# A change to a kernel

A Trainium2 kernel in raw Bass. Each change is traced through the code before it is run; then its result is given, and at the end why.

## The inputs

From the reference program:

~~~python
kernel_name = 'mk_gnn_ffn_d1_gnn_r8_d35bf4'
~~~

The reference program's inputs, by name, type and shape:

~~~text
x: float32 [6250, 256]
src: int32 [100000]
dst: int32 [100000]
edge_weight: float32 [100000]
L0_gnn_W: float32 [256, 256]
L0_gnn_b: float32 [256]
L0_gnn_W1: float32 [256, 256]
L0_gnn_b1: float32 [256]
L0_gnn_W2: float32 [256, 256]
L0_gnn_b2: float32 [256]
L0_ffn_router_w: float32 [8, 256]
L0_ffn_w1: float32 [8, 256, 256]
L0_ffn_b1: float32 [8, 256]
L0_ffn_w2: float32 [8, 256, 256]
L0_ffn_b2: float32 [8, 256]
~~~

## The kernel

This version passes the check below. Parts that the changes do not touch are left out, as marked.

~~~python
import concourse.bass as bass
from concourse import mybir
from contextlib import ExitStack
NODES, D, EDGES, EXPERTS = 6250, 256, 100000, 8
P = 128
KD = D // P
TILE = 125
TILES = NODES // TILE
PAIRS = TILES // 2
BLOCK = 8
COLS = -(-EDGES // (P * BLOCK)) * BLOCK
BLOCKS = COLS // BLOCK
FULL = EDGES // COLS
REST = EDGES - FULL * COLS
GROUP = 4
SHIFT = 9
# ... lines 17 to 31 stand in the diff
    out_v = out.rearrange("(t p) d -> p t d", p=TILE)
    table_v = xw_table.rearrange("(t p) d -> p t d", p=TILE)
    record_rows = records.rearrange("p (t r) -> (p t) r", r=3)
    ctx = ExitStack()
    with ctx:
        def sb(name, shape, dt=f32):
            return ctx.enter_context(nc.sbuf_tensor(name, shape, dt))
        def sem(name):
            return ctx.enter_context(nc.semaphore(name))
# ... lines 41 to 61 stand in the diff
        src_f = sb("src_f", [P, COLS])
        tile_f = sb("tile_f", [P, COLS])
        tile_i = src_i
        row_f = sb("row_f", [P, COLS])
        rec = sb("rec", [P, 2, BLOCK, 3])
        slot = sb("slot", [P, COLS], i32)
        hot = sb("hot", [P, 2, BLOCK + 1, TILES], bf16)
        slot_now = sb("slot_now", [P, 2, BLOCK], i32)
        index = sb("index", [P, RING, GROUP], i32)
        counts = sb("counts", [P, TILES])
# ... lines 72 to 77 left out
        total_i = sb("total_i", [P, 1], i32)
        start = sb("start", [P, TILES])
        pos_f = sb("pos_f", [P, BLOCK])
        pos_i = sb("pos_i", [P, BLOCK], i32)
        lane_i = sb("lane_i", [P, BLOCK], i32)
        at_i = sb("at_i", [P, BLOCK], i32)
        deg = sb("deg", [TILE, TILES])
        positive = sb("positive", [TILE, TILES])
        dinv = sb("dinv", [TILE, TILES])
        w_sb = sb("w_sb", [P, KD, D])
# ... lines 88 to 95 stand in the diff
        b1_col = sb("b1_col", [P, KD])
        b2_bc = sb("b2_bc", [TILE, D])
# ... lines 98 to 110 stand in the diff
        stats = sb("stats", [TILE, 2, 6])
        moments = sb("moments", [TILE, 2, 2])
# ... lines 113 to 121 stand in the diff
        esum = sb("esum", [TILE, 2])
        probs = sb("probs", [TILE, 2, EXPERTS])
        best = sb("best", [TILE, 2, 8])
        best_at = sb("best_at", [TILE, 2, 8], u32)
        best_f = sb("best_f", [TILE, 2, 8])
        two = sb("two", [TILE, 2])
        share = sb("share", [TILE, 2, 2])
        second = sb("second", [TILE, 2, EXPERTS])
# ... lines 130 to 145 stand in the diff
            return ps[:, 0:KD * 2 * TILE].rearrange("p (k n) -> p k n", k=KD)
        def nodes(ps):
            return ps[0:TILE, :].rearrange("p (s d) -> p s d", s=2)
        s_const = sem("s_const")
# ... lines 150 to 153 left out
        s_weights = sem("s_weights")
        s_chain = sem("s_chain")
        s_settle, s_settle_pool = sem("s_settle"), sem("s_settle_pool")
        s_hotc = sem("s_hotc")
        s_counted = sem("s_counted")
# ... lines 159 to 167 left out
        s_scat = [sem(f"s_scat{u}") for u in range(2)]
# ... lines 169 to 171 left out
        s_xnt = sem("s_xnt")
        s_xnts = sem("s_xnts")
        s_xwp = sem("s_xwp")
        s_xw = sem("s_xw")
        s_table = sem("s_table")
        s_meta = sem("s_meta")
        s_rows = [sem(f"s_rows{u}") for u in range(GROUP)]
        s_sel = sem("s_sel")
        s_used = sem("s_used")
        s_sum = sem("s_sum")
        s_h7 = sem("s_h7")
        s_h7t, s_h7ts = sem("s_h7t"), sem("s_h7ts")
# ... lines 184 to 186 left out
        s_achain = sem("s_achain")
        s_bchain = sem("s_bchain")
        s_tok, s_tokt, s_tokn, s_tokc = sem("s_tok"), sem("s_tokt"), sem("s_tokn"), sem("s_tokc")
# ... lines 190 to 199 stand in the diff
            sp.wait_ge(s_pad, 3)
            lots = [(0, FULL // 16 * 16, COLS), (FULL // 16 * 16, FULL, COLS), (FULL, FULL + 1, REST)]
            for arr, tile, s in ((src, src_i, s_src), (edge_weight, weight, s_wt), (dst, dst_i, s_dst)):
                for lo, hi, n in lots:
                    sp.dma_start(tile[lo:hi, 0:n],
                                 arr[lo * COLS:(hi - 1) * COLS + n].rearrange("(p c) -> p c", c=n)).then_inc(s, 16)
# ... lines 206 to 211 stand in the diff
            sp.dma_start(w1_sb[:, :, :], gnn_w1.rearrange("(k p) d -> p k d", p=P)).then_inc(s_weights, 16)
            sp.dma_start(w2_sb[:, :, :], gnn_w2.rearrange("(k p) d -> p k d", p=P)).then_inc(s_weights, 16)
# ... lines 214 to 221 stand in the diff
            with nc.allow_non_contiguous_dma(reason="bias columns"):
# ... lines 223 to 241 stand in the diff
        @block.gpsimd
        def _(pool):
            pool.memset(meta[:, :, :], 0.0).then_inc(s_zero, 1)
            pool.iota(tile_ids[:, :], [[1, TILES]], base=0, channel_multiplier=0,
                      allow_small_or_imprecise_dtypes=True).then_inc(s_const, 1)
            pool.iota(row_ids[:, :], [[1, TILE]], base=0, channel_multiplier=0,
                      allow_small_or_imprecise_dtypes=True).then_inc(s_const, 1)
            pool.iota(expert_ids[:, :], [[1, EXPERTS]], base=0, channel_multiplier=0,
                      allow_small_or_imprecise_dtypes=True).then_inc(s_const, 1)
# ... lines 251 to 259 stand in the diff
                               base=0, pattern=[[1, P]], channel_multiplier=-1).then_inc(s_const, 1)
            pool.wait_ge(s_fill, 16)
            with pool.Fori(0, BLOCKS // 2) as i:
                for u in range(2):
                    k = i * 2 + u
                    pool.wait_ge(s_now, k * 4 + 4)
                    pool.sem_inc(s_settle_pool, 1)
                    for c in range(BLOCK):
                        pool.indirect_dma_start(
                            out=record_rows,
                            in_=rec[:, u, c, :],
# ... lines 271 to 291 stand in the diff
                def __init__(self, s, base=0):
                    self.s, self.base, self.n = s, base, 0
                def settle(self):
                    dve.sem_inc(s_settle, 1)
                def link(self, ins):
                    self.n += 1
                    ins.then_inc(self.s, 1)
                    dve.wait_ge(self.s, self.base + self.n)
            V = nc.vector
            ch = Chain(s_chain)
            lo_p = FULL // 32 * 32
            V.memset(src_i[lo_p:P, REST:COLS], NODES - 1).then_inc(s_pad, 1)
            V.memset(dst_i[lo_p:P, REST:COLS], 0).then_inc(s_pad, 1)
            V.memset(weight[lo_p:P, REST:COLS], 0.0).then_inc(s_pad, 1)
            dve.wait_ge(s_src, 48)
            ch.link(V.tensor_copy(src_f[:, :], src_i[:, :]))
            ch.link(V.tensor_scalar(tile_i[:, :], src_f[:, :], 1.0 / TILE, 0.001, ALU.mult, ALU.add))
            ch.link(V.tensor_copy(tile_f[:, :], tile_i[:, :]))
            ch.link(V.scalar_tensor_tensor(out=row_f[:, :], in0=tile_f[:, :], scalar=-float(TILE), in1=src_f[:, :],
                                           op0=ALU.mult, op1=ALU.add))
            ch.link(V.tensor_scalar(src_f[:, :], row_f[:, :], 0.0, None, ALU.is_lt))
            ch.link(V.tensor_tensor(tile_f[:, :], tile_f[:, :], src_f[:, :], ALU.subtract))
# ... lines 314 to 329 stand in the diff
            ch.link(V.tensor_copy(groups_f[:, :], groups_i[:, :]))
            ch.link(V.memset(start[:, :], 1.0))
            ch.link(V.tensor_tensor_scan(cum[:, :], start[:, :], groups_f[:, :], 0.0, ALU.mult, ALU.add))
            ch.link(V.tensor_tensor(first_f[:, :], cum[:, :], groups_f[:, :], ALU.subtract))
            ch.link(V.tensor_scalar(total_i[:, :], cum[:, TILES - 1:TILES], float(RING - 1), None, ALU.add))
            ch.link(V.tensor_scalar(total_i[:, :], total_i[:, :], RING.bit_length() - 1, None, ALU.arith_shift_right))
            ch.link(V.tensor_copy(end_i[:, :], cum[:, :]))
            ch.link(V.tensor_copy(first_i[:, :], first_f[:, :]))
            dve.sem_inc(s_base, 1)
            ch.link(V.tensor_scalar(start[:, :], first_f[:, :], float(1 << SHIFT), None, ALU.mult))
            dve.wait_ge(s_wt, 48)
            PER_BLOCK = 7
            def one_hots(u, cols):
                V.tensor_tensor(hot[:, u, 0:BLOCK, :], tile_f[:, cols].unsqueeze(2).to_broadcast([P, BLOCK, TILES]),
                                tile_ids[:, :].unsqueeze(1).to_broadcast([P, BLOCK, TILES]), ALU.is_equal).then_inc(s_hot, 1)
                V.tensor_tensor(row_hot[:, u, :, :], row_f[:, cols].unsqueeze(2).to_broadcast([P, BLOCK, TILE]),
                                row_ids[:, :].unsqueeze(1).to_broadcast([P, BLOCK, TILE]), ALU.is_equal).then_inc(s_hot, 1)
            def weigh(k, u, cols):
                dve.wait_ge(s_hot, k * 3 + 2)
                V.tensor_tensor(hot_w[:, u, :, :], hot[:, u, 0:BLOCK, :],
                                weight[:, cols].unsqueeze(2).to_broadcast([P, BLOCK, TILES]), ALU.mult).then_inc(s_hot, 1)
            def slots(k, u, cols):
                rc = Chain(s_rchain, k * PER_BLOCK)
                dve.wait_ge(s_ranked, k + 1)
                rc.link(V.tensor_tensor(ranks[:, :, :], ps_rank[u][:, 0:BLOCK, :],
# ... lines 355 to 361 left out
                V.scalar_tensor_tensor(out=slot[:, cols], in0=lane_i[:, :], scalar=float(SLOT_TILES), in1=at_i[:, :],
                                       op0=ALU.mult, op1=ALU.add).then_inc(s_slot, 1)
# ... lines 364 to 387 left out
            dve.wait_ge(s_degd, BLOCKS + 3)
            ch.link(V.tensor_scalar(deg[:, :], ps_deg, 1.0, None, ALU.add))
            ch.link(V.tensor_scalar(positive[:, :], deg[:, :], 0.0, None, ALU.is_gt))
            ch.link(V.tensor_scalar(deg[:, :], deg[:, :], 1e-30, None, ALU.max))
            inverse_root(ch, dinv[:, :], deg[:, :], root_t[:, :])
            ch.link(V.tensor_tensor(dinv[:, :], dinv[:, :], positive[:, :], ALU.mult))
            def layer_norm(chain, of, to, last):
# ... lines 395 to 401 left out
                chain.link(V.tensor_scalar(var[:, :], moments[:, :, 1], EPS, None, ALU.add))
                inverse_root(chain, rstd[:, :], var[:, :], root_t[:, 0:2])
                for s in range(2):
                    last(V.tensor_scalar(to[:, s, :], of[:, s, :], moments[:, s, 0:1], rstd[:, s:s + 1],
                                         ALU.subtract, ALU.mult))
            with dve.Fori(0, PAIRS) as i:
                for s in range(2):
                    V.bn_stats(stats_all[:, ds(i * 2 + s, 1), :].rearrange("p t c -> p (t c)"),
                               xw[:, ds(i * 2 + s, 1), :].rearrange("p t d -> p (t d)")).then_inc(s_stats, 1)
            dve.wait_ge(s_stats, TILES)
            ch.settle()
            for t in range(TILES):
                V.bn_aggr(moments_all[:, t, :], stats_all[:, t, :]).then_inc(s_stats, 1)
# ... lines 415 to 422 stand in the diff
                                    rstd_all[:, ds(i * 2 + s, 1)], ALU.subtract, ALU.mult).then_inc(s_xn, 1)
                dve.wait_ge(s_xnt, i + 1)
                V.tensor_copy(xn_t[:, :, :], halves(ps_tp)).then_inc(s_xnts, 1)
                dve.wait_ge(s_xwp, i + 1)
# ... lines 427 to 434 stand in the diff
                        if u % 2 == 0:
                            dve.wait_ge(s_used, k * GROUP + u + 2 + (RING - 1) * GROUP)
                        V.tensor_scalar(select[:, u, :], row_ids[:, :],
                                        meta[:, ds(k * GROUP + u, 1), 1:2].rearrange("p t r -> p (t r)"),
                                        meta[:, ds(k * GROUP + u, 1), 2:3].rearrange("p t r -> p (t r)"),
                                        ALU.is_equal, ALU.mult).then_inc(s_sel, 1)
            selectors(0, 1)
            def both(v, n):
                return v.unsqueeze(2).to_broadcast([TILE, 2, n])
# ... lines 444 to 460 stand in the diff
                    begin = dve.value_load(first_i[0:1, ds(pair * 2, 1)], min_val=0, max_val=GROUPS - 3)
                    end = dve.value_load(end_i[0:1, ds(pair * 2 + 1, 1)], min_val=2, max_val=GROUPS - 2)
                    selectors(begin + 1, end + 1)
                    dve.wait_ge(s_sum, pair * 2 + 2)
# ... lines 465 to 472 stand in the diff
                    A.link(V.tensor_tensor(x1[:, :, :], nodes(ps_o2), x_in[:, :, :], ALU.add))
# ... lines 474 to 487 stand in the diff
                    A.link(V.reciprocal(esum[:, :], esum[:, :]))
                    A.link(V.tensor_tensor(probs[:, :, :], expo[:, :, :], both(esum[:, :], EXPERTS), ALU.mult))
# ... lines 490 to 496 left out
                    A.link(V.tensor_tensor(two[:, :], best[:, :, 0], best[:, :, 1], ALU.add))
                    A.link(V.tensor_scalar(two[:, :], two[:, :], 1e-12, None, ALU.max))
                    A.link(V.reciprocal(two[:, :], two[:, :]))
                    A.link(V.tensor_tensor(share[:, :, :], best[:, :, 0:2], both(two[:, :], 2), ALU.mult))
                    for s in range(2):
                        A.link(V.tensor_scalar(second[:, s, :], expert_ids[0:TILE, :], best_f[:, s, 1:2], share[:, s, 1:2],
                                               ALU.is_equal, ALU.mult))
                    for s in range(2):
                        A.link(V.tensor_scalar(comb_new[:, s, :], expert_ids[0:TILE, :], best_f[:, s, 0:1], share[:, s, 0:1],
# ... lines 506 to 520 stand in the diff
                if not last:
                    A.link(V.tensor_copy(comb[:, :, :], comb_new[:, :, :]))
                    assert A.n == A_LINKS, A.n
            A_LINKS = 39
            body(0, True, False)
            with dve.Fori(1, PAIRS) as pair:
                body(pair, False, False)
            body(PAIRS, False, True)
# ... lines 529 to 543 stand in the diff
                    k = i * 2 + u
                    pe.wait_ge(s_hot, k * 3 + 1)
                    T.matmul(ps_rank[u], before[:, :], hot[:, u, :, :], start=True, stop=False)
                    for c in range(BLOCK):
                        last = T.matmul(ps_rank[u][:, c + 1:BLOCK + 1, :], ones[:, :],
                                        hot[:, u, c:c + 1, :].to_broadcast([P, BLOCK - c, TILES]), start=False, stop=c == BLOCK - 1)
                    last.then_inc(s_ranked, 1)
                    pe.wait_ge(s_hot, k * 3 + 3)
                    for c in range(BLOCK):
                        last = T.matmul(ps_deg, row_hot[:, u, c, :], hot_w[:, u, c, :], start=False, stop=False)
                    last.then_inc(s_degd, 1)
            T.matmul(ps_deg, zeros[:, 0:TILE], zeros[:, 0:TILES], start=False, stop=True).then_inc(s_degd, 1)
            def transposes(of, s_of, base, per_tile=True):
                for s in range(2):
                    pe.wait_ge(s_of, base + s + 1)
                    for kd in range(KD):
                        last = T.transpose(halves(ps_tp)[:, kd, s * TILE:(s + 1) * TILE], of[:, s, kd * P:(kd + 1) * P],
                                           ident[0:TILE, 0:TILE])
                return last
            def by_nodes(ps, lhs, rhs):
                for s in range(2):
                    for kd in range(KD):
                        last = T.matmul(nodes(ps)[:, s, :], lhs[:, kd, s * TILE:(s + 1) * TILE], rhs[:, kd, :],
                                        start=kd == 0, stop=kd == KD - 1)
                return last
            def by_features(ps, lhs, rhs):
                for f in range(KD):
                    for kd in range(KD):
                        last = T.matmul(halves(ps)[:, f, :], lhs[:, kd, f * P:(f + 1) * P], rhs[:, kd, :],
                                        start=kd == 0, stop=kd == KD - 1)
# ... lines 574 to 590 stand in the diff
                    ring = (k % RING) * GROUP
                    for u in range(GROUP):
                        pe.wait_ge(s_rows[u], k * 16 + 16)
# ... lines 594 to 642 stand in the diff
                if not last:
                    pe.wait_ge(s_tokn, pair + 1)
                    pe.wait_ge(s_x1, pair + 1)
                    for s in range(2):
                        for kd in range(KD):
                            done = T.matmul(ps_o2[0:TILE, s * EXPERTS:(s + 1) * EXPERTS],
# ... lines 649 to 669 stand in the diff
                body(pair, False, False)
            body(PAIRS, False, True)
        @block.scalar
        def _(act):
            S = nc.scalar
# ... lines 675 to 689 stand in the diff
                def gelu(e):
# ... lines 691 to 706 stand in the diff
                        S.activation(r1_t[:, f, :], halves(ps_m1)[:, f, :], ACT.Relu, bias=b1_col[:, f:f + 1]).then_inc(s_r1, 1)
                gelu(2)
                gelu(3)
                gelu(4)
                if not last:
                    act.wait_ge(s_tokt, pair + 1)
                    act.wait_ge(s_log, pair)
                    S.activation(tok_new[:, :, :], halves(ps_tp), ACT.Copy).then_inc(s_tokn, 1)
                gelu(5)
                if not last:
                    act.wait_ge(s_shift, pair + 1)
# ... lines 718 to 730 stand in the diff
            body(PAIRS, False, True)
_INS = ['x', 'src', 'dst', 'edge_weight', 'L0_gnn_W', 'L0_gnn_b', 'L0_gnn_W1', 'L0_gnn_b1', 'L0_gnn_W2', 'L0_gnn_b2',
        'L0_ffn_router_w', 'L0_ffn_w1', 'L0_ffn_b1', 'L0_ffn_w2', 'L0_ffn_b2']
_OUTS = [((6250, 256), 'float32')]
def kernel(**inputs):
# ... lines 736 to 745 left out
    for i, (shape, dtype) in enumerate(_OUTS):
# ... lines 747 to 751 left out
~~~

## The check

Each version is built for the chip and then run in the instruction-level simulator with its race detector on. The run must end, and the outputs must be finite and agree with the reference within bounds. A version can fail by a data race, a semaphore race, a deadlock, NaN or inf, wrong values, a read of memory that it has not written, or a refusal by the build. The simulator fills memory that was never written with NaN and refuses most reads of bytes that still belong to an earlier tile. The race detector takes semaphore waits and drains, with what follows from them, as order. Queue order serves between TensorE's matmuls and transposes, except in the row-tile case below; on another engine it does not order a compute instruction's write after an earlier compute instruction's read, whatever the distance. It also counts as data races, when nothing orders them, two engines on one PSUM bank and 32-partition quadrant, reads included; two matmuls from different row tiles of one tiling mode into one bank and quadrant; and two Pool instructions in which different Q7 cores both read or both write the same 16 partitions, the cores being counted from each operand's start partition. A wait on an engine's compute instruction covers its earlier compute instructions. Most reads of SBUF or PSUM bytes last written under another tensor's name are refused, padding included.

## Change 1, to the kernel above

~~~diff
--- before.py
+++ after.py
@@ -17,15 +17,14 @@
 RING = 8
 GROUPS = -(-(COLS // GROUP + TILES) // RING) * RING
 SLOT_TILES = GROUPS * GROUP
-COUNT_COLS = 56
-COUNT_STEPS = COLS // COUNT_COLS
 EPS = 1e-5
 def build(nc, x, src, dst, edge_weight, gnn_w, gnn_b, gnn_w1, gnn_b1, gnn_w2, gnn_b2,
           router_w, w1, b1, w2, b2, out):
+    f32r = mybir.dt.float32r
     f32, bf16, i32, u32 = mybir.dt.float32, mybir.dt.bfloat16, mybir.dt.int32, mybir.dt.uint32
     ALU, ACT, AX = mybir.AluOpType, mybir.ActivationFunctionType, mybir.AxisListType
     ds = bass.ds
-    assert GROUP * P == 1 << SHIFT and COLS % COUNT_COLS == 0 and BLOCKS % 2 == 0
+    assert GROUP * P == 1 << SHIFT and BLOCKS % 2 == 0
     records = nc.dram_tensor("records", [P, SLOT_TILES * 3], f32, kind="Internal").ap()
     xw_table = nc.dram_tensor("xw_table", [NODES, D], f32, kind="Internal").ap()
     x_v = x.rearrange("(t p) d -> p t d", p=TILE)
@@ -41,21 +40,38 @@
         ident = sb("ident", [P, P])
         before = sb("before", [P, P], bf16)
         ones = sb("ones", [P, P], bf16)
+        ones_f = sb("ones_f", [P, P])
+        tile_b = sb("tile_b", [P, COLS], bf16)
+        same = sb("same", [P, 2, COLS], bf16)
+        counts_p = sb("counts_p", [P, TILES])
         zeros = sb("zeros", [P, 2 * D], bf16)
         tile_ids = sb("tile_ids", [P, TILES])
         row_ids = sb("row_ids", [P, TILE])
         expert_ids = sb("expert_ids", [P, EXPERTS])
-        rows = sb("rows", [P, RING * GROUP, D])
-        spare = [rows[:, :, :].rearrange("p t d -> p (t d)"), 0]
-        def early(n):
-            spare[1] += n
-            assert spare[1] <= RING * GROUP * D
-            return spare[0][:, spare[1] - n:spare[1]]
-        count_hot = early(COUNT_COLS * TILES).bitcast(bf16).rearrange("p (u c b) -> p u c b", u=2, b=TILES)
-        hot_w = early(2 * BLOCK * TILES).rearrange("p (u c b) -> p u c b", u=2, b=TILES)
-        row_hot = early(2 * BLOCK * TILE).rearrange("p (u c b) -> p u c b", u=2, b=TILE)
-        ranks = early(BLOCK * TILES).rearrange("p (c b) -> p c b", b=TILES)
-        picked = early(BLOCK * TILES).rearrange("p (c b) -> p c b", b=TILES)
+        shared = sb("shared", [P, TILES * D + EXPERTS * KD * D])
+        place = [0]
+        def part(n):
+            place[0] += n
+            assert place[0] <= TILES * D + EXPERTS * KD * D
+            return shared[:, place[0] - n:place[0]]
+        def part_of(rows, a, b):
+            return part(a * b)[0:rows, :].rearrange("p (a b) -> p a b", b=b)
+        xw = part_of(TILE, TILES, D)
+        hot_w = part(2 * BLOCK * TILES).rearrange("p (u c b) -> p u c b", u=2, b=TILES)
+        row_hot = part(2 * BLOCK * TILE).rearrange("p (u c b) -> p u c b", u=2, b=TILE)
+        ranks = part_of(P, BLOCK, TILES)
+        picked = part_of(P, BLOCK, TILES)
+        place[0] = TILES * D
+        stage = part(EXPERTS * KD * D).rearrange("p (e k d) -> p e k d", k=KD, d=D)
+        place[0] = 0
+        rows = part_of(P, RING * GROUP, D)
+        own = part_of(TILE, 2, D)
+        select = part_of(P, GROUP, TILE)
+        h7, x1, tok = part_of(TILE, 2, D), part_of(TILE, 2, D), part_of(TILE, 2, D)
+        h7_t, r1_t = part_of(P, KD, 2 * TILE), part_of(P, KD, 2 * TILE)
+        tok_new = part_of(P, KD, 2 * TILE)
+        hid = part(2 * KD * 2 * TILE).rearrange("p (u k n) -> p u k n", u=2, k=KD)
+        acc, acc_first, out_sb = part_of(TILE, 2, D), part_of(TILE, 2, D), part_of(TILE, 2, D)
         src_i = sb("src_i", [P, COLS], i32)
         dst_i = sb("dst_i", [P, COLS], i32)
         weight = sb("weight", [P, COLS])
@@ -88,8 +104,8 @@
         w1_sb = sb("w1_sb", [P, KD, D])
         w2_sb = sb("w2_sb", [P, KD, D])
         router_sb = sb("router_sb", [P, KD, EXPERTS])
-        ew1 = sb("ew1", [P, EXPERTS, KD, D])
-        ew2 = sb("ew2", [P, EXPERTS, KD, D])
+        ew1_hi, ew1_lo = sb("ew1_hi", [P, EXPERTS, KD, D], f32r), sb("ew1_lo", [P, EXPERTS, KD, D], f32r)
+        ew2_hi, ew2_lo = sb("ew2_hi", [P, EXPERTS, KD, D], f32r), sb("ew2_lo", [P, EXPERTS, KD, D], f32r)
         eb1 = sb("eb1", [P, EXPERTS, KD])
         eb2 = sb("eb2", [EXPERTS, D])
         b_bc = sb("b_bc", [TILE, D])
@@ -98,13 +114,7 @@
         x_in = sb("x_in", [TILE, 2, D])
         xn = sb("xn", [TILE, 2, D])
         xn_t = sb("xn_t", [P, KD, 2 * TILE])
-        xw = sb("xw", [TILE, TILES, D])
         meta = sb("meta", [P, SLOT_TILES, 3])
-        select = sb("select", [P, GROUP, TILE])
-        h7 = sb("h7", [TILE, 2, D])
-        h7_t = sb("h7_t", [P, KD, 2 * TILE])
-        r1_t = sb("r1_t", [P, KD, 2 * TILE])
-        x1 = sb("x1", [TILE, 2, D])
         stats_all = sb("stats_all", [TILE, TILES, 6])
         moments_all = sb("moments_all", [TILE, TILES, 2])
         rstd_all = sb("rstd_all", [TILE, TILES])
@@ -113,9 +123,7 @@
         rstd = sb("rstd", [TILE, 2])
         var = sb("var", [TILE, 2])
         root_t = sb("root_t", [TILE, TILES])
-        tok = sb("tok", [TILE, 2, D])
-        tok_new = sb("tok_new", [P, KD, 2 * TILE])
-        tok_t = sb("tok_t", [P, KD, 2 * TILE])
+        tok_hi, tok_lo = sb("tok_hi", [P, KD, 2 * TILE], f32r), sb("tok_lo", [P, KD, 2 * TILE], f32r)
         top = sb("top", [TILE, 2])
         shifted = sb("shifted", [TILE, 2, EXPERTS])
         expo = sb("expo", [TILE, 2, EXPERTS])
@@ -130,16 +138,13 @@
         comb_new = sb("comb_new", [TILE, 2, EXPERTS])
         comb = sb("comb", [TILE, 2, EXPERTS])
         comb_t = sb("comb_t", [EXPERTS, 2 * TILE])
-        hid = sb("hid", [P, 2, KD, 2 * TILE])
-        acc = sb("acc", [TILE, 2, D])
-        acc_first = sb("acc_first", [TILE, 2, D])
-        out_sb = sb("out_sb", [TILE, 2, D])
+        hid_hi, hid_lo = sb("hid_hi", [P, 2, KD, 2 * TILE], f32r), sb("hid_lo", [P, 2, KD, 2 * TILE], f32r)
         def bank(name):
             return ctx.enter_context(nc.psum_tensor(name, [P, 512], f32))
         ps_sum, ps_tp, ps_m1, ps_o2 = bank("ps_sum"), bank("ps_tp"), bank("ps_m1"), bank("ps_o2")
         ps_g = [bank("ps_g0"), bank("ps_g1")]
         ps_y = [bank("ps_y0"), bank("ps_y1")]
-        ps_count = ps_sum[:, 0:BLOCK * TILES]
+        ps_count = ps_sum[:, 0:TILES]
         ps_rank = [ps_g[u][:, 0:(BLOCK + 1) * TILES].rearrange("p (c b) -> p c b", b=TILES) for u in range(2)]
         ps_deg = ps_y[0][0:TILE, 0:TILES]
         def halves(ps):
@@ -190,10 +195,16 @@
         s_log, s_shift, s_exp = sem("s_log"), sem("s_shift"), sem("s_exp")
         s_comb, s_ct, s_cts, s_by, s_acc = sem("s_comb"), sem("s_ct"), sem("s_cts"), sem("s_by"), sem("s_acc")
         s_g, s_gelu = sem("s_g"), sem("s_gelu")
+        s_hi = sem("s_hi")
+        s_lo = sem("s_lo")
         s_y = sem("s_y")
         s_yused = sem("s_yused")
+        s_tokl = sem("s_tokl")
+        s_stage, s_split = sem("s_stage"), sem("s_split")
+        s_own = sem("s_own")
         s_out, s_store = sem("s_out"), sem("s_store")
-        WEIGHT_LOADS = 12
+        s_free = sem("s_free")
+        WEIGHT_LOADS = 10
         block = ctx.enter_context(nc.Block())
         @block.sync
         def _(sp):
@@ -206,6 +217,8 @@
             sp.wait_ge(s_zero, 1)
             sp.dma_start(records, meta[:, :, :].rearrange("p t r -> p (t r)")).then_inc(s_fill, 16)
             sp.dma_start(xw[:, :, :], x_v).then_inc(s_xin, 16)
+            def load_own(pair):
+                sp.dma_start(own, table_v[:, ds(pair * 2, 2), :]).then_inc(s_own, 16)
             def load_x(pair):
                 sp.dma_start(x_in[:, :, :], x_v[:, ds(pair * 2, 2), :]).then_inc(s_xp, 16)
             sp.dma_start(w_sb[:, :, :], gnn_w.rearrange("(k p) d -> p k d", p=P)).then_inc(s_weights, 16)
@@ -214,8 +227,6 @@
             for k in range(KD):
                 sp.dma_start(router_sb[:, k, :], router_w[:, k * P:(k + 1) * P].rearrange("e p -> p e"),
                              allow_slow_non_contiguous=True).then_inc(s_weights, 16)
-            sp.dma_start(ew1[:, :, :, :], w1.rearrange("e (k p) d -> p e k d", p=P)).then_inc(s_weights, 16)
-            sp.dma_start(ew2[:, :, :, :], w2.rearrange("e (k p) d -> p e k d", p=P)).then_inc(s_weights, 16)
             sp.dma_start(eb2[:, :], b2).then_inc(s_weights, 16)
             sp.dma_start(b_bc[:, :], gnn_b.partition_broadcast(TILE)).then_inc(s_weights, 16)
             sp.dma_start(b2_bc[:, :], gnn_b2.partition_broadcast(TILE)).then_inc(s_weights, 16)
@@ -223,19 +234,30 @@
                 sp.dma_start(b1_col[:, :], gnn_b1.rearrange("(k p) -> p k", p=P)).then_inc(s_weights, 16)
                 sp.dma_start(eb1[:, :, :], b1.rearrange("e (k p) -> p e k", p=P)).then_inc(s_weights, 16)
             load_x(0)
+            sp.wait_ge(s_xw, 1)
+            sp.dma_start(stage, w1.rearrange("e (k p) d -> p e k d", p=P)).then_inc(s_stage, 16)
             with sp.Fori(0, PAIRS) as i:
-                sp.wait_ge(s_xw, i * 2 + 2)
+                sp.wait_ge(s_xw, i * 2 + 3)
                 sp.dma_start(table_v[:, ds(i * 2, 2), :], xw[:, ds(i * 2, 2), :]).then_inc(s_table, 16)
+            sp.wait_ge(s_split, 2)
+            sp.dma_start(stage, w2.rearrange("e (k p) d -> p e k d", p=P)).then_inc(s_stage, 16)
+            sp.wait_ge(s_table, 16 * PAIRS)
+            load_own(0)
             for u in range(2):
                 sp.wait_ge(s_scat[u], 16 * COLS // 2)
             sp.dma_start(meta[:, :, :].rearrange("p t r -> p (t r)"), records).then_inc(s_meta, 16)
             def store(pair):
                 sp.dma_start(out_v[:, ds(pair * 2, 2), :], out_sb[:, :, :]).then_inc(s_store, 16)
+            sp.sem_inc(s_free, 1)
             with sp.Fori(1, PAIRS) as q:
+                sp.wait_ge(s_sum, q * 2)
+                load_own(q)
                 sp.wait_ge(s_x1, q)
                 load_x(q)
                 sp.wait_ge(s_out, q)
                 store(q - 1)
+                sp.wait_ge(s_store, q * 16)
+                sp.sem_inc(s_free, 1)
             sp.wait_ge(s_out, PAIRS)
             store(PAIRS - 1)
             sp.wait_ge(s_store, 16 * PAIRS)
@@ -251,9 +273,10 @@
             pool.memset(ident[:, :], 0.0).then_inc(s_const, 1)
             pool.memset(before[:, :], 1.0).then_inc(s_const, 1)
             pool.memset(ones[:, :], 1.0).then_inc(s_const, 1)
+            pool.memset(ones_f[:, :], 1.0).then_inc(s_const, 1)
             pool.memset(zeros[:, :], 0.0).then_inc(s_const, 1)
             pool.memset(hot[:, :, :, :], 0.0).then_inc(s_const, 1)
-            pool.wait_ge(s_const, 8)
+            pool.wait_ge(s_const, 9)
             pool.affine_select(out=ident[:, :], in_=ident[:, :], compare_op=ALU.not_equal, fill=1.0,
                                base=0, pattern=[[-1, P]], channel_multiplier=1).then_inc(s_const, 1)
             pool.affine_select(out=before[:, :], in_=before[:, :], compare_op=ALU.is_gt, fill=0.0,
@@ -271,21 +294,27 @@
                             out_offset=bass.IndirectOffsetOnAxis(ap=slot_now[:, u, c:c + 1], axis=0),
                             in_offset=None).then_inc(s_scat[u], 16)
             pool.wait_ge(s_base, 1)
-            total = pool.value_load(total_i[0:1, 0:1], min_val=1, max_val=GROUPS // RING)
+            total = pool.value_load(total_i[0:1, 0:1], min_val=2, max_val=GROUPS // RING)
             pool.wait_ge(s_meta, 16)
             pool.wait_ge(s_table, 16 * PAIRS)
-            with pool.Fori(0, total) as i:
+            def ring_turn(i, first):
                 for v in range(RING):
                     k = i * RING + v
-                    pool.wait_ge(s_used, k * GROUP + GROUP)
+                    if not first:
+                        pool.wait_ge(s_used, k * GROUP + GROUP)
                     pool.tensor_copy(index[:, v, :], meta[:, ds(k * GROUP, GROUP), 0].bitcast(i32)).then_inc(s_index, 1)
                     pool.wait_ge(s_index, k + 1)
+                    pool.sem_inc(s_settle_pool, 1)
                     for u in range(GROUP):
-                        pool.wait_ge(s_rows[u], k * 16)
-                        pool.sem_inc(s_settle_pool, 1)
+                        if not (first and v == 0):
+                            pool.wait_ge(s_rows[u], k * 16)
+                            pool.sem_inc(s_settle_pool, 1)
                         pool.indirect_dma_start(
                             out=rows[:, v * GROUP + u, :], out_offset=None, in_=xw_table,
                             in_offset=bass.IndirectOffsetOnAxis(ap=index[:, v, u:u + 1], axis=0)).then_inc(s_rows[u], 16)
+            ring_turn(0, True)
+            with pool.Fori(1, total) as i:
+                ring_turn(i, False)
         @block.vector
         def _(dve):
             class Chain:
@@ -314,16 +343,14 @@
             ch.link(V.scalar_tensor_tensor(out=row_f[:, :], in0=src_f[:, :], scalar=float(TILE), in1=row_f[:, :],
                                            op0=ALU.mult, op1=ALU.add))
             dve.sem_inc(s_row, 1)
-            dve.wait_ge(s_const, 10)
-            with dve.Fori(0, COUNT_STEPS // 2) as i:
-                for u in range(2):
-                    dve.wait_ge(s_counted, i * 2 + u + 1)
-                    V.tensor_tensor(
-                        count_hot[:, u, :, :],
-                        tile_f[:, ds(i * (2 * COUNT_COLS) + u * COUNT_COLS, COUNT_COLS)].unsqueeze(2).to_broadcast([P, COUNT_COLS, TILES]),
-                        tile_ids[:, :].unsqueeze(1).to_broadcast([P, COUNT_COLS, TILES]), ALU.is_equal).then_inc(s_hotc, 1)
-            dve.wait_ge(s_counted, COUNT_STEPS + 3)
-            ch.link(V.tensor_reduce(counts[:, :], ps_count.rearrange("p (c b) -> p b c", b=TILES), AX.X, ALU.add))
+            ch.link(V.tensor_copy(tile_b[:, :], tile_f[:, :]))
+            dve.wait_ge(s_const, 11)
+            with dve.Fori(0, TILES // 10) as i:
+                for u in range(10):
+                    V.tensor_scalar(same[:, u % 2, :], tile_b[:, :], tile_ids[:, ds(i * 10 + u, 1)], 0.0, ALU.is_equal, ALU.add,
+                                    accum_out=counts_p[:, ds(i * 10 + u, 1)]).then_inc(s_hotc, 1)
+            dve.wait_ge(s_counted, 1)
+            ch.link(V.tensor_copy(counts[:, :], ps_count))
             ch.link(V.tensor_scalar(groups_i[:, :], counts[:, :], float((1 << SHIFT) - 1), None, ALU.add))
             ch.link(V.tensor_scalar(groups_i[:, :], groups_i[:, :], SHIFT, None, ALU.arith_shift_right))
             ch.link(V.tensor_scalar(groups_i[:, :], groups_i[:, :], 1, None, ALU.max))
@@ -415,8 +442,8 @@
             dve.wait_ge(s_stats, 2 * TILES)
             ch.link(V.tensor_scalar(deg[:, :], moments_all[:, :, 1], EPS, None, ALU.add))
             inverse_root(ch, rstd_all[:, :], deg[:, :], root_t[:, :])
+            dve.sem_inc(s_xw, 1)
             with dve.Fori(0, PAIRS) as i:
-                dve.wait_ge(s_xnt, i)
                 for s in range(2):
                     V.tensor_scalar(xn[:, s, :], xw[:, ds(i * 2 + s, 1), :].rearrange("p t d -> p (t d)"),
                                     moments_all[:, ds(i * 2 + s, 1), 0:1].rearrange("p t c -> p (t c)"),
@@ -427,8 +454,16 @@
                 for s in range(2):
                     V.tensor_scalar(xw[:, ds(i * 2 + s, 1), :].rearrange("p t d -> p (t d)"), nodes(ps_o2)[:, s, :],
                                     dinv[:, ds(i * 2 + s, 1)], None, ALU.mult).then_inc(s_xw, 1)
+            for n, (hi, lo) in enumerate(((ew1_hi, ew1_lo), (ew2_hi, ew2_lo))):
+                dve.wait_ge(s_stage, 16 * n + 16)
+                V.tensor_copy(hi[:, :, :, :], stage).then_inc(s_split, 1)
+                dve.wait_ge(s_split, 2 * n + 1)
+                V.tensor_tensor(lo[:, :, :, :], stage, hi[:, :, :, :].bitcast(f32), ALU.subtract).then_inc(s_split, 1)
+            dve.wait_ge(s_table, 16 * PAIRS)
+            dve.wait_ge(s_split, 4)
             dve.wait_ge(s_meta, 16)
-            dve.sem_inc(s_yused, 1)
+            dve.sem_inc(s_yused, 2)
+            dve.sem_inc(s_lo, 2)
             def selectors(begin, end):
                 with dve.Fori(begin, end) as k:
                     for u in range(GROUP):
@@ -444,17 +479,23 @@
             def body(pair, first, last):
                 prev = pair - 1
                 A = Chain(s_achain, pair * A_LINKS)
+                def second_part(e):
+                    if first:
+                        return
+                    dve.wait_ge(s_hi, prev * EXPERTS + e + 1)
+                    V.tensor_tensor(hid_lo[:, e % 2, :, :], hid[:, e % 2, :, :], hid_hi[:, e % 2, :, :].bitcast(f32),
+                                    ALU.subtract).then_inc(s_lo, 1)
                 def add_expert(e):
                     if first:
                         return
-                    dve.wait_ge(s_y, prev * EXPERTS + e + 2)
+                    dve.wait_ge(s_y, prev * EXPERTS + e + 3)
                     if e == EXPERTS - 1:
-                        dve.wait_ge(s_store, prev * 16)
-                    for s in range(2):
-                        ins = V.scalar_tensor_tensor(
+                        dve.wait_ge(s_free, prev + 1)
+                    for s in range(2):
+                        V.scalar_tensor_tensor(
                             out=(out_sb if e == EXPERTS - 1 else acc)[:, s, :], in0=nodes(ps_y[e % 2])[:, s, :],
-                            scalar=comb[:, s, e:e + 1], in1=(acc if e else acc_first)[:, s, :], op0=ALU.mult, op1=ALU.add)
-                        ins.then_inc(s_bchain, 1)
+                            scalar=comb[:, s, e:e + 1], in1=(acc if e else acc_first)[:, s, :],
+                            op0=ALU.mult, op1=ALU.add).then_inc(s_bchain, 1)
                     dve.wait_ge(s_bchain, prev * 2 * EXPERTS + 2 * e + 2)
                     dve.sem_inc(s_yused, 1)
                 if not last:
@@ -465,8 +506,10 @@
                     for s in range(2):
                         V.scalar_tensor_tensor(out=h7[:, s, :], in0=nodes(ps_sum)[:, s, :], scalar=dinv[:, ds(pair * 2 + s, 1)],
                                                in1=b_bc[:, :], op0=ALU.mult, op1=ALU.add).then_inc(s_h7, 1)
+                second_part(0)
+                second_part(1)
+                second_part(2)
                 add_expert(0)
-                add_expert(1)
                 if not last:
                     dve.wait_ge(s_o2, pair + 1)
                     dve.wait_ge(s_xp, pair * 16 + 16)
@@ -474,14 +517,16 @@
                     dve.sem_inc(s_x1, 1)
                     A.link(V.tensor_tensor(x1[:, :, :], x1[:, :, :], b2_bc[:, :].unsqueeze(1).to_broadcast([TILE, 2, D]), ALU.add))
                     layer_norm(A, x1, tok, lambda ins: ins.then_inc(s_tok, 1))
+                second_part(3)
+                add_expert(1)
+                second_part(4)
                 add_expert(2)
-                add_expert(3)
-                add_expert(4)
                 if not last:
                     logits = ps_o2[0:TILE, 0:2 * EXPERTS].rearrange("p (s e) -> p s e", e=EXPERTS)
                     dve.wait_ge(s_log, pair + 1)
                     A.link(V.tensor_reduce(top[:, :], logits, AX.X, ALU.max))
                     V.tensor_tensor(shifted[:, :, :], logits, both(top[:, :], EXPERTS), ALU.subtract).then_inc(s_shift, 1)
+                second_part(5)
                 if not last:
                     dve.wait_ge(s_exp, pair + 1)
                     A.link(V.tensor_reduce(esum[:, :], expo[:, :, :], AX.X, ALU.add))
@@ -506,15 +551,20 @@
                                                ALU.is_equal, ALU.mult))
                     A.link(V.tensor_tensor(comb_new[:, :, :], comb_new[:, :, :], second[:, :, :], ALU.add))
                     dve.sem_inc(s_comb, 1)
+                add_expert(3)
+                second_part(6)
+                add_expert(4)
+                second_part(7)
                 add_expert(5)
                 if not last:
+                    dve.wait_ge(s_tokc, pair + 1)
+                    V.tensor_tensor(tok_lo[:, :, :], halves(ps_tp), tok_hi[:, :, :].bitcast(f32), ALU.subtract).then_inc(s_tokl, 1)
                     dve.wait_ge(s_tok, pair * 2 + 2)
                     A.link(V.tensor_tensor(acc_first[:, :, :], x1[:, :, :], tok[:, :, :], ALU.add))
-                add_expert(6)
-                if not last:
                     dve.wait_ge(s_by, pair + 1)
                     A.link(V.tensor_tensor(acc_first[:, :, :], nodes(ps_o2), acc_first[:, :, :], ALU.add))
                     dve.sem_inc(s_acc, 1)
+                add_expert(6)
                 add_expert(7)
                 if not first:
                     dve.sem_inc(s_out, 1)
@@ -529,15 +579,9 @@
         @block.tensor
         def _(pe):
             T = nc.tensor
-            pe.wait_ge(s_const, 10)
-            T.matmul(ps_count, ones[:, :], zeros[:, 0:BLOCK * TILES], start=True, stop=False).then_inc(s_counted, 2)
-            with pe.Fori(0, COUNT_STEPS // 2) as i:
-                for u in range(2):
-                    pe.wait_ge(s_hotc, i * 2 + u + 1)
-                    for c in range(0, COUNT_COLS, BLOCK):
-                        last = T.matmul(ps_count, ones[:, :], count_hot[:, u, c:c + BLOCK, :].rearrange("p c b -> p (c b)"), start=False, stop=False)
-                    last.then_inc(s_counted, 1)
-            T.matmul(ps_count, ones[:, :], zeros[:, 0:BLOCK * TILES], start=False, stop=True).then_inc(s_counted, 1)
+            pe.wait_ge(s_const, 11)
+            pe.wait_ge(s_hotc, TILES)
+            T.matmul(ps_count, ones_f[:, :], counts_p[:, :], start=True, stop=True).then_inc(s_counted, 1)
             T.matmul(ps_deg, zeros[:, 0:TILE], zeros[:, 0:TILES], start=True, stop=False).then_inc(s_degd, 2)
             with pe.Fori(0, BLOCKS // 2) as i:
                 for u in range(2):
@@ -574,17 +618,16 @@
                 return last
             pe.wait_ge(s_weights, 16 * WEIGHT_LOADS)
             with pe.Fori(0, PAIRS) as i:
-                pe.wait_ge(s_xnts, i)
                 transposes(xn, s_xn, i * 2).then_inc(s_xnt, 1)
                 pe.wait_ge(s_xnts, i + 1)
-                pe.wait_ge(s_xw, i * 2)
+                pe.wait_ge(s_xw, i * 2 + 1)
                 by_nodes(ps_o2, xn_t, w_sb).then_inc(s_xwp, 1)
-            pe.wait_ge(s_xw, PAIRS * 2)
+            pe.wait_ge(s_xw, PAIRS * 2 + 1)
+            pe.wait_ge(s_split, 4)
             pe.wait_ge(s_base, 1)
             pe.sem_inc(s_used, RING * GROUP)
-            pe.sem_inc(s_y, 1)
+            pe.sem_inc(s_y, 2)
             def tile_sum(pair, s, begin, end):
-                tile = pair * 2 + s
                 total = nodes(ps_sum)[:, s, :]
                 T.matmul(total, zeros[0:P, 0:TILE], zeros[:, 0:D], start=True, stop=False)
                 with pe.Fori(begin, end) as k:
@@ -594,49 +637,65 @@
                         pe.wait_ge(s_sel, k * GROUP + u + 1)
                         T.matmul(total, select[:, u, :], rows[:, ds(ring + u, 1), :].rearrange("p c d -> p (c d)"),
                                  start=False, stop=False).then_inc(s_used, 1)
-                T.matmul(total, ident[0:TILE, 0:TILE], xw[:, ds(tile, 1), :].rearrange("p c d -> p (c d)"),
+                if s == 0:
+                    pe.wait_ge(s_own, pair * 16 + 16)
+                T.matmul(total, ident[0:TILE, 0:TILE], own[:, s, :],
                          start=False, stop=True).then_inc(s_sum, 1)
             def body(pair, first, last):
                 prev = pair - 1
+                def products(ps, lhs, rhs):
+                    terms = [(kd, l, r) for kd in range(KD) for l, r in ((0, 0), (0, 1), (1, 0))]
+                    for n, (kd, l, r) in enumerate(terms):
+                        done = T.matmul(ps, lhs(kd, l), rhs(kd, r), start=n == 0, stop=n == len(terms) - 1)
+                    return done
                 def up(e):
                     if first:
                         return
                     if e == 0:
-                        pe.wait_ge(s_tokc, prev + 1)
-                    by_features(ps_g[e % 2], ew1[:, e, :, :], tok_t).then_inc(s_g, 1)
+                        pe.wait_ge(s_tokl, prev + 1)
+                    if e >= 2:
+                        pe.wait_ge(s_gelu, prev * 2 * EXPERTS + 2 * e - 2)
+                    w, t = (ew1_hi, ew1_lo), (tok_hi, tok_lo)
+                    for f in range(KD):
+                        done = products(halves(ps_g[e % 2])[:, f, :], lambda kd, l: w[l][:, e, kd, f * P:(f + 1) * P],
+                                        lambda kd, r: t[r][:, kd, :])
+                    done.then_inc(s_g, 1)
                 def down(e):
                     if first:
                         return
-                    pe.wait_ge(s_gelu, prev * 2 * EXPERTS + 2 * e + 2)
-                    pe.wait_ge(s_yused, prev * EXPERTS + e)
-                    by_nodes(ps_y[e % 2], hid[:, e % 2, :, :], ew2[:, e, :, :]).then_inc(s_y, 1)
-                if not last:
-                    pe.wait_ge(s_h7, pair * 2)
+                    pe.wait_ge(s_lo, prev * EXPERTS + e + 3)
+                    pe.wait_ge(s_yused, prev * EXPERTS + e + 1)
+                    w, h = (ew2_hi, ew2_lo), (hid_hi, hid_lo)
+                    for s in range(2):
+                        done = products(nodes(ps_y[e % 2])[:, s, :],
+                                        lambda kd, l: h[l][:, e % 2, kd, s * TILE:(s + 1) * TILE], lambda kd, r: w[r][:, e, kd, :])
+                    done.then_inc(s_y, 1)
+                if not last:
                     begin = pe.value_load(first_i[0:1, ds(pair * 2, 1)], min_val=0, max_val=GROUPS - 2)
                     middle = pe.value_load(end_i[0:1, ds(pair * 2, 1)], min_val=1, max_val=GROUPS - 1)
                     end = pe.value_load(end_i[0:1, ds(pair * 2 + 1, 1)], min_val=2, max_val=GROUPS)
+                    pe.wait_ge(s_h7, pair * 2)
                     tile_sum(pair, 0, begin, middle)
                     tile_sum(pair, 1, middle, end)
                 up(0)
+                if not last:
+                    pe.wait_ge(s_tokl, pair)
+                    transposes(h7, s_h7, pair * 2).then_inc(s_h7t, 1)
                 up(1)
-                if not last:
-                    pe.wait_ge(s_tokc, pair)
-                    transposes(h7, s_h7, pair * 2).then_inc(s_h7t, 1)
-                down(0)
                 if not last:
                     pe.wait_ge(s_h7ts, pair + 1)
                     pe.wait_ge(s_cts, pair)
                     by_features(ps_m1, w1_sb, h7_t).then_inc(s_m1, 1)
                 up(2)
-                down(1)
+                down(0)
                 if not last:
                     pe.wait_ge(s_r1, pair * 2 + 2)
                     pe.wait_ge(s_acc, pair)
                     by_nodes(ps_o2, r1_t, w2_sb).then_inc(s_o2, 1)
                 up(3)
+                down(1)
+                up(4)
                 down(2)
-                up(4)
-                down(3)
                 if not last:
                     transposes(tok, s_tok, pair * 2).then_inc(s_tokt, 1)
                 up(5)
@@ -649,21 +708,22 @@
                                             tok_new[:, kd, s * TILE:(s + 1) * TILE], router_sb[:, kd, :],
                                             start=kd == 0, stop=kd == KD - 1)
                     done.then_inc(s_log, 1)
+                down(3)
+                up(6)
                 down(4)
-                up(6)
-                down(5)
                 up(7)
                 if not last:
                     pe.wait_ge(s_comb, pair + 1)
                     for s in range(2):
                         done = T.transpose(ps_m1[0:EXPERTS, s * TILE:(s + 1) * TILE], comb_new[:, s, :], ident[0:TILE, 0:TILE])
                     done.then_inc(s_ct, 1)
-                down(6)
+                down(5)
                 if not last:
                     pe.wait_ge(s_cts, pair + 1)
                     for s in range(2):
                         done = T.matmul(nodes(ps_o2)[:, s, :], comb_t[:, s * TILE:(s + 1) * TILE], eb2[:, :], start=True, stop=True)
                     done.then_inc(s_by, 1)
+                down(6)
                 down(7)
             body(0, True, False)
             with pe.Fori(1, PAIRS) as pair:
@@ -675,15 +735,19 @@
             act.wait_ge(s_dst, 48)
             act.wait_ge(s_wt, 48)
             act.wait_ge(s_row, 1)
-            with act.Fori(0, BLOCKS // 2) as i:
+            def block_records(i, first):
                 for u in range(2):
                     cols = ds(i * (2 * BLOCK) + u * BLOCK, BLOCK)
-                    act.wait_ge(s_scat[u], i * (16 * BLOCK))
+                    if not first:
+                        act.wait_ge(s_scat[u], i * (16 * BLOCK))
                     S.activation(rec[:, u, :, 0].bitcast(i32), dst_i[:, cols], ACT.Copy).then_inc(s_now, 1)
                     S.activation(rec[:, u, :, 1], row_f[:, cols], ACT.Copy).then_inc(s_now, 1)
                     S.activation(rec[:, u, :, 2], weight[:, cols], ACT.Copy).then_inc(s_now, 1)
                     act.wait_ge(s_slot, i * 2 + u + 1)
                     S.activation(slot_now[:, u, :], slot[:, cols], ACT.Copy).then_inc(s_now, 1)
+            block_records(0, True)
+            with act.Fori(1, BLOCKS // 2) as i:
+                block_records(i, False)
             act.wait_ge(s_weights, 16 * WEIGHT_LOADS)
             def body(pair, first, last):
                 prev = pair - 1
@@ -691,16 +755,20 @@
                     if first:
                         return
                     act.wait_ge(s_g, prev * EXPERTS + e + 1)
-                    act.wait_ge(s_y, prev * EXPERTS + e)
+                    act.wait_ge(s_lo, prev * EXPERTS + e + 1)
                     for f in range(KD):
                         S.activation(hid[:, e % 2, f, :], halves(ps_g[e % 2])[:, f, :], ACT.Gelu,
                                      bias=eb1[:, e, f:f + 1]).then_inc(s_gelu, 1)
+                    act.wait_ge(s_gelu, prev * 2 * EXPERTS + 2 * e + 2)
+                    act.wait_ge(s_y, prev * EXPERTS + e + 1)
+                    S.activation(hid_hi[:, e % 2, :, :], hid[:, e % 2, :, :], ACT.Copy).then_inc(s_hi, 1)
                 gelu(0)
-                gelu(1)
                 if not last:
                     act.wait_ge(s_h7t, pair + 1)
                     act.wait_ge(s_m1, pair)
                     S.activation(h7_t[:, :, :], halves(ps_tp), ACT.Copy).then_inc(s_h7ts, 1)
+                gelu(1)
+                if not last:
                     act.wait_ge(s_m1, pair + 1)
                     act.wait_ge(s_o2, pair)
                     for f in range(KD):
@@ -718,13 +786,14 @@
                     act.wait_ge(s_comb, pair)
                     S.activation(expo[:, :, :], shifted[:, :, :], ACT.Exp).then_inc(s_exp, 1)
                 gelu(6)
-                gelu(7)
                 if not last:
                     act.wait_ge(s_ct, pair + 1)
                     act.wait_ge(s_by, pair)
                     S.activation(comb_t[:, :], ps_m1[0:EXPERTS, 0:2 * TILE], ACT.Copy).then_inc(s_cts, 1)
+                gelu(7)
+                if not last:
                     act.wait_ge(s_g, pair * EXPERTS)
-                    S.activation(tok_t[:, :, :], halves(ps_tp), ACT.Copy).then_inc(s_tokc, 1)
+                    S.activation(tok_hi[:, :, :], halves(ps_tp), ACT.Copy).then_inc(s_tokc, 1)
             body(0, True, False)
             with act.Fori(1, PAIRS) as pair:
                 body(pair, False, False)
~~~

### Trace

1. Hunks in order.
   - Constants: COUNT_COLS goes, f32r is added.
   - SBUF: `ones_f`, `tile_b`, `same` and `counts_p` are new. One tensor `shared` now holds `xw`, the block buffers, `stage`, `rows`, `own`, `select`, `h7`, `hid`, `acc` and `out_sb`.
   - Expert weights and `tok_t` become hi/lo f32r pairs, and `hid` gets such a pair beside it.
   - `ps_count` shrinks to 50 columns.
   - Semaphores s_hi, s_lo, s_tokl, s_stage, s_split, s_own and s_free are added; WEIGHT_LOADS is 10.
   - SP: `own` loads, `stage` loads, s_free.
   - Pool: one more memset, and the first ring turn is peeled.
   - DVE: new count, split, `second_part`, and a new order of experts.
   - PE: one count matmul, three-term products, new order.
   - ACT: first block peeled, `hid_hi` copy, `tok_hi`.

2. Sizes. COLS = 784, BLOCKS = 98, TILES = 50, PAIRS = 25, GROUPS = 248, SLOT_TILES = 992. `shared` has 12800 + 4096 = 16896 floats.
   - First layout: xw 0–12800, hot_w to 13600, row_hot to 15600, ranks to 16000, picked to 16400. `stage` is 12800–16896.
   - Last layout: rows 0–8192, own to 8704, select to 9204, h7/x1/tok to 10740, h7_t/r1_t to 11740, tok_new to 12240, hid to 13240, acc/acc_first/out_sb to 14776. All asserts hold.

3. Does SBUF hold it? Bytes per partition, rounded to 32:
   - constants through expert_ids 8256
   - shared 67584, giving 75840
   - six edge arrays 18816, giving 94656
   - rec, slot, hot, slot_now, index, counts 5568, giving 100224
   - the six left-out lines, if each is one [P, TILES] array, 1344, giving 101568
   - total_i through dinv 1056, giving 102624
   - w_sb, w1, w2, router 6208, giving 108832
   - four expert tensors 65536, giving 174368
   - biases 3168, giving 177536
   - x_in, xn, xn_t 6112, giving 183648
   - meta 11904, giving 195552
   - statistics and root_t 2240, giving 197792
   - tok_hi/lo 4032, giving 201824
   - router smalls 704, giving 202528
   - comb_t 1024 and hid_hi/lo 8000, giving 211552

   The Trainium skill's SBUF page leaves about 208 KiB. It fits by about 1,200 bytes; the left-out names are the unseen part.

4. Constants. The memsets and iotas give 3 + ident, before, ones, ones_f, zeros, hot = 9, and two selects make 11. Pool waits for 9, DVE and PE for 11. Weight loads: 3 + 2 router + eb2, b_bc, b2_bc + b1_col, eb1 = 10, which matches.

5. New count. Each of the 50 instructions writes `same[:, u % 2, :]` and `counts_p[:, ds(i * 10 + u, 1)]`. `is_equal` leaves 0/1, exact in bf16, and ids up to 49 are exact too. The accumulator output is fp32, at most 784. PE waits `s_hotc, TILES`, so all columns are written before the fp32 matmul by `ones_f`. DVE copies after `s_counted` 1.
   - Can two unfenced writes of one half of `same` count as a race? Nothing reads `same`. The stated rule withholds queue order from a write after an earlier read, and this is write after write on one in-order engine, two main instructions apart. The Trainium skill does not say how a detector sees it, so this stays the open risk.

6. Early overlays. x is loaded to 0–12800 while the block buffers sit above 12800, so they are disjoint. `stage` is loaded after `s_xw` 1, which DVE gives after `s_degd` 101 and after the later chains, so PE's reads of hot_w/row_hot and DVE's use of ranks are over.

7. xn loop, with `s_xnt, i` and `s_xnts, i` removed. Trip i−1 of DVE already waited `s_xnt, i`, and trip i−1 of PE waited `s_xnts, i`. Both are closed by the remaining waits. `s_xw, i*2+1` covers the base of 1. SP's last trip waits 51 = 1 + 50.

8. Split. SP loads w1, DVE makes hi (s_split 1), waits, makes lo (2). SP waits 2 after the table stores and loads w2; DVE waits s_stage 32 and reaches 4. SP's table waits depend only on DVE's finished loop, so there is no cycle. PE waits s_split 4 before it reads weights.

9. Late overlays against xw and stage.
   - `rows`: Pool waits s_table 400.
   - `own`: SP waits the same.
   - `select` and `h7`: DVE waits s_table and s_split 4.
   - `hid`: ACT waits `s_lo` at least 1, raised after those waits.
   - h7_t, r1_t and tok_new follow PE work on DVE's outputs.

   All accesses go under the one name `shared`.

10. Pool's peeled turn. The four left-out slot waits concern unused rows. At k = 8 it waits s_used 36 = 32 + 4, so group 0 is consumed. Total is near 25 turns, so min_val=2 holds.

11. hid double buffering, pair 1 (prev 0).
    - gelu(2) waits s_lo 3: base 2 plus second_part(0), so the reads of hid[0] by copy and subtraction are done. Its copy waits s_y 3: base 2 plus down(0), so hid_hi[0] is free.
    - second_part(2) waits s_hi 3, which carries that order to hid_lo.
    - Across pairs, gelu(0) of prev = 1 waits s_lo 9 = 2 + 7, which is second_part(6) on the same half.

12. PSUM.
    - up(2) waits s_gelu 2, gelu(0)'s two activations. up(0) and up(1) have no such wait, but up(0) waits `s_tokl, prev + 1`. DVE gives that after s_tokc, which ACT gives after gelu(7) with its s_gelu wait, so both banks are free.
    - down(2) waits s_yused 3 = base 2 + add_expert(0).
    - ps_tp: tok_lo is read after s_tokc, and `transposes(h7)` waits s_tokl. ACT, DVE and PE never meet there.
    - tok_hi waits s_g pair*8, all earlier ups.
    - ps_sum: PE waits s_base, after DVE's count copy.

13. Deadlock walk over a middle pair.
    - PE: up0, h7T, up1, m1, up2, down0, o2, up3, down1, up4, down2, tokT, up5, log, down3, up6, down4, up7, ct, down5, by, down6, down7.
    - second_part(2) needs gelu(2), which needs up2, down0 and r1; down0 needs only second_part(0).
    - second_part(4) needs down2, which needs add_expert(0), earlier on DVE.
    - second_part(5) needs down3: second_part(3) and add_expert(1), both earlier.
    - second_part(6) needs down4, which needs add_expert(2). second_part(7) needs cts and down5: comb, second_part(5), add_expert(3), all earlier.
    - tokc follows gelu(7); down7 needs add_expert(5), placed before the tokc wait. No cycle.

14. SP loop. s_free starts at 1, and trip q adds one after `s_store` q*16. add_expert(7) in body q waits q; body 25 waits 25 = 1 + 24. `load_own(q)` waits s_sum 2q, so both matmuls on the old rows are over. Trip q needs s_out q only from body q, whose own and x_in are already issued.

15. Chain counts. A_LINKS stays 39: links moved, none was added. f32r operands are written as f32r by DVE or ACT, then read by matmuls with both operands f32r, N = 250 or 256. Three terms keep close to fp32 accuracy.

16. Weighing. No fault was followed to a failure. What remains is the unfenced rewrite of `same`, the margin of about 1,200 bytes and the builder's f32r rules. The riskiest new access is up(0)/up(1) over ps_g, closed by `pe.wait_ge(s_tokl, prev + 1)`. The forecast is that the version passes.

Verdict before the run: it passes the check (chance of passing: 75 in 100).

### Result

The version failed with a data race.

~~~text
RaceCondition: Single-core race (core 0)
WRITE(same) without proper synchronization with prior op WRITE(same) which is DVE instruction #12, but this WRITE is only synchronized with DVE instructions through #11.
Prior Instruction I-768 : DVE TensorScalarPtr out=[dt.bfloat16@same_set:[[1568, 128], [1, 784]], dt.float32@counts_p_set:R[DVE_tmp_766][[50, 128], [1, 1]]] in=[dt.bfloat16@tile_b_set:[[784, 128], [1, 784]], dt.float32@tile_ids_set:R[DVE_tmp_769][[50, 128], [1, 1]], 0] op0=AluOpType.is_equal reverse0=False op1=AluOpType.add reverse1=False apply_transpose=False is_tensor_scalar_addr=False is_scalar_tensor_tensor=False is_tensor_tensor_scan=False negate_second_output=False  update:S[s_hotc]++1
Current Instruction I-786 : DVE TensorScalarPtr out=[dt.bfloat16@same_set:[[1568, 128], [1, 784]], dt.float32@counts_p_set:R[DVE_tmp_784][[50, 128], [1, 1]]] in=[dt.bfloat16@tile_b_set:[[784, 128], [1, 784]], dt.float32@tile_ids_set:R[DVE_tmp_787][[50, 128], [1, 1]], 0] op0=AluOpType.is_equal reverse0=False op1=AluOpType.add reverse1=False apply_transpose=False is_tensor_scalar_addr=False is_scalar_tensor_tensor=False is_tensor_tensor_scan=False negate_second_output=False  update:S[s_hotc]++1
~~~

## Why change 1 failed

Another version passed the same check. Against the failing version:

~~~diff
--- before.py
+++ after.py
@@ -345,8 +345,10 @@
             dve.sem_inc(s_row, 1)
             ch.link(V.tensor_copy(tile_b[:, :], tile_f[:, :]))
             dve.wait_ge(s_const, 11)
+            dve.sem_inc(s_hotc, 2)
             with dve.Fori(0, TILES // 10) as i:
                 for u in range(10):
+                    dve.wait_ge(s_hotc, i * 10 + u + 1)
                     V.tensor_scalar(same[:, u % 2, :], tile_b[:, :], tile_ids[:, ds(i * 10 + u, 1)], 0.0, ALU.is_equal, ALU.add,
                                     accum_out=counts_p[:, ds(i * 10 + u, 1)]).then_inc(s_hotc, 1)
             dve.wait_ge(s_counted, 1)
@@ -580,7 +582,7 @@
         def _(pe):
             T = nc.tensor
             pe.wait_ge(s_const, 11)
-            pe.wait_ge(s_hotc, TILES)
+            pe.wait_ge(s_hotc, TILES + 2)
             T.matmul(ps_count, ones_f[:, :], counts_p[:, :], start=True, stop=True).then_inc(s_counted, 1)
             T.matmul(ps_deg, zeros[:, 0:TILE], zeros[:, 0:TILES], start=True, stop=False).then_inc(s_degd, 2)
             with pe.Fori(0, BLOCKS // 2) as i:
@@ -679,7 +681,8 @@
                     tile_sum(pair, 1, middle, end)
                 up(0)
                 if not last:
-                    pe.wait_ge(s_tokl, pair)
+                    if not first:
+                        pe.wait_ge(s_tokl, pair)
                     transposes(h7, s_h7, pair * 2).then_inc(s_h7t, 1)
                 up(1)
                 if not last:
~~~

The cause is the new loop `V.tensor_scalar(same[:, u % 2, :], ...)`, which has no wait between its trips. The printed DVE code gives 3 memsets and 8 chained instructions before it, so `tile_b`'s copy is #11, and its link waits for it. #12 is then u = 0, writing `same[:, 0, :]`. The current instruction I-786 is u = 2, which writes the same half and is synchronised only through #11.

The deciding rule comes from the check and the message: semaphore waits and drains, with what follows from them, give order, while among compute instructions queue order is granted only between TensorE's matmuls and transposes, except in the row-tile case. The message applies this to write after write, two DVE instructions apart.

The repair adds `dve.sem_inc(s_hotc, 2)` and `dve.wait_ge(s_hotc, i * 10 + u + 1)`. At u = 2 the wait is 3, that is 2 plus the completion of #12. In general each write waits for the one two before it. PE's wait becomes `TILES + 2`, so all 50 instructions are still covered. These lines really order the writes. The third hunk has no part in this: for the first pair it only drops `pe.wait_ge(s_tokl, pair)` with pair 0, a wait for 0 that holds at once.

A chip would give the same output either way. No instruction reads `same`, and each instruction's count goes to its own column of `counts_p`, so whichever write lands last is harmless. Only the checker objects.

The trace in hindsight. Step 5 went wrong. It found the exact pair, "two unfenced writes of one half of `same`", then left it open because nothing reads the buffer and because the stated rule speaks of a write after a read. That an unread scratch buffer or one in-order engine exempts write after write was assumed. The check's list of what counts as order, waits and drains, already excluded it.

The removed block showed the need too. `dve.wait_ge(s_counted, i * 2 + u + 1)` protected `count_hot`: in its loop PE raised `s_counted` only after its own wait on `s_hotc`, so DVE's earlier write of that half was covered. With the PE step gone, that cover went as well. Step 16 named this rewrite as a leftover but ranked `up(0)`/`up(1)` riskier, although a wait closes those.

Step 3's sum is borne out as to fit: the passing version has the same tensors and builds. Step 10 is incomplete, without effect on the result: it speaks of four left-out waits. Those are the `s_rows` waits for 0 at v = 0, but the peeled turn also leaves out eight `s_used` waits, for 4 to 32, which PE's `pe.sem_inc(s_used, RING * GROUP)` alone would have met. No other false step was found.

To carry over. When a loop that handed a double buffer to another engine is replaced by one that only rewrites a scratch output on VectorE, check that a wait or an explicit drain covers the earlier write of the same half. This checker demands such a wait or an explicit drain even if nothing reads the buffer.
